# A change to a kernel

A Trainium2 kernel in raw Bass. Each change is traced through the code before it is run; then its result is given, and at the end why.

## The inputs

From the reference program:

~~~python
kernel_name = 'mk_adj_ffn_d1_adj_256_28a5c7'
~~~

The reference program's inputs, by name, type and shape:

~~~text
x: float32 [128, 128, 256]
adj: float32 [128, 128, 128]
L0_gnn_epsilon: float32 []
L0_gnn_W1: float32 [256, 1024]
L0_gnn_b1: float32 [1024]
L0_gnn_rms_weight: float32 [1024]
L0_gnn_W2: float32 [1024, 256]
L0_gnn_b2: float32 [256]
L0_ffn_router_w: float32 [8, 256]
L0_ffn_w1: float32 [8, 256, 256]
L0_ffn_b1: float32 [8, 256]
L0_ffn_w2: float32 [8, 256, 256]
L0_ffn_b2: float32 [8, 256]
~~~

## The kernel

This version passes the check below. Parts that the changes do not touch are left out, as marked.

~~~python
from contextlib import ExitStack
import concourse.bass as bass
from concourse import mybir
F32 = mybir.dt.float32
F32R = mybir.dt.float32r
U32 = mybir.dt.uint32
I32 = mybir.dt.int32
ALU = mybir.AluOpType
ACT = mybir.ActivationFunctionType
AX_X = mybir.AxisListType.X
P = 128
LN_EPS = 1e-5
RMS_EPS = 1e-6
MASKED = -3.0e38
CHUNK_GROUPS = (6, 6, 6, 6, 6, 2)
BS = 256
SCATTER_GROUPS = 3
TAIL_BLOCKS = 8
TAIL_COMBINE = 2
class Plan:
    def __init__(self, NG, NE, GB):
        self.NG = NG
# ... lines 23 to 74 left out
    def row_of(self, n):
        _, _, n0, nb = self.chunks[self.chunk_of[n]]
        k = n - n0
        even = (nb + 1 - n0 % 2) // 2
        if n % 2 == 0:
            return n0 + (k // 2 if n0 % 2 == 0 else (k - 1) // 2)
        return n0 + even + (k // 2 if n0 % 2 else (k - 1) // 2)
    def halves(self, c):
        _, _, n0, nb = self.chunks[c]
        return (nb + 1 - n0 % 2) // 2
    def at(self, table, it):
        return table.get(it, [])
    def late_out(self, it):
        before = self.at(self.run, it - 1)
        return before[-1] if before and it <= self.NG else None
    def turned_first(self, it):
        return [m for m in self.at(self.run, it)
                if m < 2 or self.avail[self.chunk_of[m]] > self.it_of[m - 2]]
    def turned_after(self, n):
        m = n + 2
        return m if m < self.blocks and self.avail[self.chunk_of[m]] <= self.it_of[n] else None
    def turned_in(self, m):
        return self.it_of[m] if m in self.turned_first(self.it_of[m]) else self.it_of[m - 2]
    def rows_first(self, it):
        return [m for m in range(self.blocks) if self.avail[self.chunk_of[m]] == it
                and (m < 2 or self.turned_in(m - 2) < it)]
    def rows_after(self, m):
        k = m + 2
        return k if k < self.blocks and self.avail[self.chunk_of[k]] <= self.turned_in(m) else None
    def first_weights(self, it):
        return [m for m in range(self.blocks) if self.avail[self.chunk_of[m]] == it
                and (m < 2 or self.it_of[m - 2] < it)]
    def first_weights_after(self, n):
        k = n + 2
        return k if k < self.blocks and self.avail[self.chunk_of[k]] <= self.it_of[n] else None
    def out_in(self, n):
        it = self.it_of[n]
        if self.at(self.run, it)[-1] == n:
            if it < self.NG:
                return it + 1
            return self.it_of[n + 1] if n + 1 < self.blocks else it
        return it
    def second_weights(self, it):
        return [m for m in range(self.blocks) if self.avail[self.chunk_of[m]] == it
                and (m < 2 or self.out_in(m - 2) < it)]
    def second_weights_after(self, n):
        k = n + 2
        return k if k < self.blocks and self.avail[self.chunk_of[k]] <= self.out_in(n) else None
    def outs_after(self, n):
        it = self.it_of[n]
        o = []
        if n > 0 and self.out_in(n - 1) == it and self.late_out(it) != n - 1:
            o.append(n - 1)
        if n == self.blocks - 1:
            o.append(n)
        return o
def gnn_moe_kernel(nc, x, adj, eps, W1, b1, rms_w, W2, b2, router_w, w1, eb1, w2, eb2, out):
    NB, N, D = x.shape
    H = W1.shape[1]
    NE = router_w.shape[0]
    GB = 4
    T = GB * N
    NG = NB // GB
    KC = D // P
    NJ = H // P
    NA = 3
    BT = BS // P
    assert (N, D, T, KC, BT) == (P, 256, 512, 2, 2)
    plan = Plan(NG, NE, GB)
    NBLK, NTM, NBM = plan.blocks, plan.nt_max, plan.nb_max
    ROWS_MAX = NBM * BS
    EXPERT_MAX = -(-NTM * P // BS)
    xs_dram = [nc.dram_tensor(f"xs{i}", [ROWS_MAX, D], F32, kind="Internal").ap() for i in range(2)]
    ys_dram = [nc.dram_tensor(f"ys{i}", [ROWS_MAX, D], F32, kind="Internal").ap() for i in range(2)]
    x2_dram = nc.dram_tensor("x2d", [NG, P, GB * D], F32, kind="Internal").ap()
    xn2_dram = nc.dram_tensor("xn2d", [NG, P, GB * D], F32, kind="Internal").ap()
    w1_dram = nc.dram_tensor("w1d", [NE, P, 2 * KC * D], F32, kind="Internal").ap()
    w2_dram = nc.dram_tensor("w2d", [NE, P, 2 * KC * D], F32, kind="Internal").ap()
    b2_dram = nc.dram_tensor("b2d", [NE, P, D], F32, kind="Internal").ap()
    with ExitStack() as ctx:
        def sb(name, shape, dt=F32):
            return ctx.enter_context(nc.sbuf_tensor(name, shape, dt))
# ... lines 157 to 161 left out
        before = sb("before", [P, P], F32R)
# ... lines 163 to 171 left out
        ROWS = 2 * NJ + 2 * KC * NE
# ... lines 173 to 176 left out
        wr = cols[:, 2 * NJ + KC * NE:ROWS].rearrange("p (k e) -> p k e", k=KC)
        b2_row = sb("b2_row", [P, D])
        c2_col = sb("c2_col", [P, KC])
        s0_col = sb("s0_col", [P, 1])
        bb = sb("bb", [P, NJ + 1])
        x_in = sb("x_in", [P, 3, GB, D])
        adj_in = sb("adj_in", [P, 2, GB, N])
        xn = sb("xn", [P, GB, D])
        quad = xn[:, :, :].rearrange("p b d -> p (b d)").rearrange("p (k t) -> p k t", k=KC)
        xn_hi, xn_lo = sb("xn_hi", [P, GB, D], F32R), sb("xn_lo", [P, GB, D], F32R)
        adjT_hi, adjT_lo = sb("adjT_hi", [P, GB, N], F32R), sb("adjT_lo", [P, GB, N], F32R)
        agg = sb("agg", [P, KC, T])
        agg_hi, agg_lo = sb("agg_hi", [P, KC, T], F32R), sb("agg_lo", [P, KC, T], F32R)
        y = sb("y", [P, NA, T])
        act_hi, act_lo = sb("act_hi", [P, NA, T], F32R), sb("act_lo", [P, NA, T], F32R)
        rb = sb("rb", [P, T])
        diag = sb("diag", [P, GB, N])
        x2 = sb("x2", [P, GB, D])
        xn2 = sb("xn2", [P, GB, D])
        xT = sb("xT", [P, KC, T])
# ... lines 197 to 208 left out
        bT_hi, bT_lo = sb("bT_hi", [P, 2, KC, BS], F32R), sb("bT_lo", [P, 2, KC, BS], F32R)
        gelu = sb("gelu", [P, KC, BS])
        gelu_hi, gelu_lo = sb("gelu_hi", [P, 2, KC, BS], F32R), sb("gelu_lo", [P, 2, KC, BS], F32R)
# ... lines 212 to 230 left out
        both = sb("both", [P, NE, NTM], F32R)
# ... lines 232 to 249 left out
        def bank(name):
            return ctx.enter_context(nc.psum_tensor(name, [P, 512], F32))
        A = [bank("A0"), bank("A1")]
        O = [bank("O0"), bank("O1")]
        X = [bank("X0"), bank("X1")]
        F = [bank("F0"), bank("F1")]
        S = {}
        def sem(name):
            S[name] = ctx.enter_context(nc.semaphore("s_" + name))
        for name in ["xl0", "xl1", "xl2", "adj0", "adj1", "small", "W1", "W2", "eb2", "eb_out", "ew0", "ew1", "ew_out0", "ew_out1", "zero",
                     "res_out", "norm_out", "stg0", "stg1", "stg2", "sc0", "sc1", "sc2", "rows0", "rows1",
                     "w1_0", "w1_1", "w2_0", "w2_1", "b2_0", "b2_1", "b2_row", "ys0", "ys1", "res0", "res1",
                     "yg0", "yg1", "yg2", "yg3", "out0", "out1"]:
            sem(name)
        for name in ["const", "turn", "setup", "hid", "prj", "adjT", "xT", "logit", "agg", "V", "ss", "rms", "rank",
                     "bH", "bY", "bT"]:
            sem(name)
        for name in ["rb", "adj_hi", "silu", "act_hi", "xn_hi", "xT_sb", "agg_sb", "gelu", "gelu_hi", "bT_hi", "tanh",
                     "W_hi", "W1T_a"]:
            sem(name)
        for name in ["ones", "cols", "gram", "W_lo", "W1T_v", "epsI", "diag", "x2", "st1", "ag1", "ve1", "st2n", "ag2", "ve2", "updown", "res",
                     "xn", "xn2", "y", "act_lo", "adj_lo", "xn_lo", "agg_hi", "agg_lo", "P", "ms1", "ms2",
                     "lg", "ra", "rc", "gelu_lo", "bT_lo", "yb", "part", "part2", "sum"]:
            sem(name)
        for name in ["pow1", "pow2", "powr", "xb", "eps"]:
            sem(name)
        CONST = 9 + 2 * len(chunk_tiles)
        RA, RA_GAP = 13, 11
        RC, RC_SLOT = 31, 20
        SMALL = 16 * 6
        def J(g, j):
            return g * NJ + j + 1
        def K(g, c):
            return g * KC + c + 1
        def uses(k, ring):
            return k // ring + 1
        def scattered(c):
            last = plan.chunks[c][0] + plan.chunks[c][1]
            return [16 * 2 * GB * len([g for g in range(last) if g % 3 == s]) for s in range(3)]
        def block_rows(dram, n):
            c = plan.chunk_of[n]
            k = plan.row_of(n) - plan.chunks[c][2]
            return dram[c % 2][k * BS:(k + 1) * BS, :].rearrange("(t p) d -> p t d", p=P)
        def burst(it):
            return len(plan.at(plan.run, it)) >= 4
        def out_bank(n):
            it = plan.out_in(n)
            last = plan.at(plan.run, min(it, NG))[-1]
            return (last - n) % 2
# ... lines 299 to 301 left out
            def load_x(g):
                sp.dma_start(x_in[:, g % 3, :, :], x[g * GB:(g + 1) * GB, :, :].rearrange("b n d -> n b d")).then_inc(S[f"xl{g % 3}"], 16)
            def load_adj(g):
                sp.dma_start(adj_in[:, g % 2, :, :], adj[g * GB:(g + 1) * GB, :, :].rearrange("b n m -> n b m")).then_inc(S[f"adj{g % 2}"], 16)
            def chunk_rows(n):
                for s, v in enumerate(scattered(plan.chunk_of[n])):
                    sp.wait_ge(S[f"sc{s}"], v)
            def load_rows(n):
                if n >= 2:
                    sp.wait_ge(S["bT"], n - 1)
                sp.dma_start(xb[:, n % 2, :, :], block_rows(xs_dram, n)).then_inc(S[f"rows{n % 2}"], 16)
            known = {}
            def know(n):
                if n is None or n in known:
                    return
                c = plan.chunk_of[n]
                if n < plan.chunks[c][2] + 2:
                    sp.wait_ge(S["rc"], RC * (c + 1))
                e = sp.value_load(expert_no[0:1, plan.row_of(n):plan.row_of(n) + 1], min_val=0, max_val=NE - 1)
                new = sp.value_load(fresh[0:1, plan.row_of(n):plan.row_of(n) + 1], min_val=0, max_val=1)
                known[n] = e, new
            def load_first(n):
                know(n)
                e, new = known[n]
                if n >= 2:
                    sp.wait_ge(S["bH"], n - 1)
                sp.dma_start(w1_in[:, n % 2, :, :, :].rearrange("p s k f -> p (s k f)").bitcast(F32).unsqueeze(1),
                             w1_dram[bass.ds(e, 1), :, :].rearrange("e p f -> p e f"), cond=new).then_inc(S[f"w1_{n % 2}"], 16)
            def load_second(n):
                know(n)
                e, new = known[n]
                if n >= 2:
                    sp.wait_ge(S["bY"], n - 1)
                sp.dma_start(w2_in[:, n % 2, :, :, :].rearrange("p s k f -> p (s k f)").bitcast(F32).unsqueeze(1),
                             w2_dram[bass.ds(e, 1), :, :].rearrange("e p f -> p e f"), cond=new).then_inc(S[f"w2_{n % 2}"], 16)
            def load_bias(n):
                know(n)
                e, new = known[n]
                if n >= 2:
                    sp.wait_ge(S["yb"], n - 1)
                sp.dma_start(b2_in[:, n % 2, :].unsqueeze(1),
                             b2_dram[bass.ds(e, 1), :, :].rearrange("e p f -> p e f"), cond=new).then_inc(S[f"b2_{n % 2}"], 16)
            def store_block(n):
                c = plan.chunk_of[n]
                if c >= 2 and n == plan.chunks[c][2]:
                    g_end = plan.chunks[c - 2][0] + plan.chunks[c - 2][1]
                    sp.wait_ge(S["sum"], g_end * GB)
                sp.wait_ge(S["yb"], n + 1)
                sp.dma_start(block_rows(ys_dram, n), yb[:, n % 2, :, :]).then_inc(S[f"ys{n % 2}"], 16)
                m = plan.second_weights_after(n)
                if m is not None:
                    load_bias(m)
            def after_out(n):
                m = plan.second_weights_after(n)
                if m is not None:
                    load_second(m)
            def after_turn(n):
                m = plan.rows_after(n)
                if m is not None:
                    load_rows(m)
# ... lines 362 to 371 left out
            def load_expert(e):
                sp.dma_start(ew_stage[:, e % 2, 0, :].rearrange("p (k f) -> p k f", k=KC),
                             w1[e].rearrange("(k p) f -> p k f", p=P)).then_inc(S[f"ew{e % 2}"], 16)
                sp.dma_start(ew_stage[:, e % 2, 1, :].rearrange("p (k f) -> p k f", k=KC),
                             w2[e].rearrange("(k p) f -> p k f", p=P)).then_inc(S[f"ew{e % 2}"], 16)
            def store_expert(e):
                sp.wait_ge(S["part"], 2 * e + 1)
                sp.dma_start(w1_dram[e], w1_in[:, e % 2, :, :, :].rearrange("p s k f -> p (s k f)").bitcast(F32)).then_inc(S[f"ew_out{e % 2}"], 16)
                sp.wait_ge(S["part"], 2 * e + 2)
                sp.dma_start(w2_dram[e], w2_in[:, e % 2, :, :, :].rearrange("p s k f -> p (s k f)").bitcast(F32)).then_inc(S[f"ew_out{e % 2}"], 16)
# ... lines 382 to 462 left out
        def _(pool):
# ... lines 464 to 479 left out
            def add_eps(g):
                if g < 2:
                    pool.wait_ge(S["epsI"], 1)
                pool.wait_ge(S[f"adj{g % 2}"], 16 * uses(g, 2))
                pool.tensor_tensor(adj_in[:, g % 2, :, :], adj_in[:, g % 2, :, :],
                                   eps_ident[:, :].unsqueeze(1).broadcast_to([P, GB, N]), ALU.add).then_inc(S["eps"], 1)
# ... lines 486 to 514 left out
            def body(it):
# ... lines 516 to 533 left out
                if n < NG:
                    pool.wait_ge(S["ms2"], n + 1)
                    pool.tensor_tensor(rrms[:, :], ms[:, 1, :], neg_half[:, :], ALU.pow).then_inc(S["powr"], 1)
                if burst(it):
# ... lines 538 to 543 left out
            def scatter_halves(it):
                return [(g, ts) for g in plan.at(plan.scatter, it) for ts in ((0, 1), (2, 3))]
            def power_of_sums(q):
                pool.wait_ge(S["ve2"], q + 1)
                pool.tensor_tensor(rstd[:, 1, :], var_eps[:, 1, :], neg_half[:, :], ALU.pow).then_inc(S["pow2"], 1)
            def power_of_rows(n):
                pool.wait_ge(S["ve1"], n + 1)
                pool.tensor_tensor(rstd[:, 0, :], var_eps[:, 0, :], neg_half[:, :], ALU.pow).then_inc(S["pow1"], 1)
# ... lines 552 to 556 left out
        def _(act):
            act.dma_start(eps_col[:, :], eps.partition_broadcast(P)).then_inc(S["small"], 16)
            act.dma_start(rows[0:NJ], b1.rearrange("(j p) -> j p", p=P)).then_inc(S["small"], 16)
            act.dma_start(rows[NJ:2 * NJ], rms_w.rearrange("(j p) -> j p", p=P)).then_inc(S["small"], 16)
            r0 = 2 * NJ
            act.dma_start(rows[r0:r0 + KC * NE], eb1.rearrange("e (k p) -> (e k) p", p=P)).then_inc(S["small"], 16)
# ... lines 563 to 565 left out
            def turn_high(m):
                act.wait_ge(S["bT"], m + 1)
                act.activation(bT_hi[:, m % 2, :, :].rearrange("p k s -> p (k s)"), F[0][:, :], ACT.Copy).then_inc(S["bT_hi"], 1)
            def split_W(n):
                src, dst = ((W1_stage, W1_hi), (W2_stage, W2_hi))[n]
                act.wait_ge(S[("W1", "W2")[n]], 16)
                act.activation(dst[:, :, :], src, ACT.Copy).then_inc(S["W_hi"], 1)
            def split_expert(e):
                act.wait_ge(S[f"ew{e % 2}"], 32 * (e // 2 + 1))
                if e >= 2:
                    act.wait_ge(S[f"ew_out{e % 2}"], 32 * (e // 2))
                for w, dst in enumerate((w1_in, w2_in)):
                    act.activation(dst[:, e % 2, 0, :, :].rearrange("p k f -> p (k f)"), ew_stage[:, e % 2, w, :], ACT.Copy).then_inc(S["W_hi"], 1)
            def copy_rms(g):
                act.wait_ge(S["rms"], g + 1)
                if g >= 1:
                    act.wait_ge(S["y"], J(g - 1, NJ - 1))
                act.activation(rb[:, :], X[1][:, :], ACT.Copy).then_inc(S["rb"], 1)
            def body(it):
                g, q, n = it, it - 1, it + 1
                gnn, nxt, prv = 0 <= it < NG, n < NG, 0 <= q < NG
                def silu(j):
                    act.wait_ge(S["y"], J(g, j))
                    act.activation(y[:, J(g, j) % NA, :], y[:, J(g, j) % NA, :], ACT.Silu, scale=rms_w_col[:, j:j + 1]).then_inc(S["silu"], 1)
                def high(j):
                    act.wait_ge(S["silu"], J(g, j))
                    if J(g, j) > NA:
                        act.wait_ge(S["prj"], J(g, j) - NA)
                    act.activation(act_hi[:, J(g, j) % NA, :], y[:, J(g, j) % NA, :], ACT.Copy).then_inc(S["act_hi"], 1)
                def copy_agg(c):
                    act.wait_ge(S["agg"], K(n, c))
                    act.activation(agg[:, c, :], X[c][:, :], ACT.Copy).then_inc(S["agg_sb"], 1)
                def copy_xT(c):
                    act.wait_ge(S["xT"], K(q, c))
                    if q >= 1:
                        act.wait_ge(S["logit"], q)
                    act.activation(xT[:, c, :], X[1 - c][:, :], ACT.Copy).then_inc(S["xT_sb"], 1)
                if gnn and not burst(g - 1):
                    copy_rms(g)
                if gnn:
                    silu(0)
                    high(0)
                if nxt:
                    act.wait_ge(S["adjT"], n + 1)
                    if n >= 1:
                        act.wait_ge(S["agg"], K(n - 1, KC - 1))
                    act.activation(adjT_hi[:, :, :].rearrange("p b n -> p (b n)"), X[0][:, :], ACT.Copy).then_inc(S["adj_hi"], 1)
                if gnn:
                    silu(1)
                    high(1)
                if prv:
                    copy_xT(0)
                if gnn:
                    silu(2)
                    high(2)
                if nxt:
                    act.wait_ge(S["xn"], GB * (n + 1))
                    if n >= 1:
                        act.wait_ge(S["agg"], K(n - 1, KC - 1))
                    act.activation(xn_hi[:, :, :], xn[:, :, :], ACT.Copy).then_inc(S["xn_hi"], 1)
                if gnn:
                    silu(3)
                    high(3)
                if prv:
                    copy_xT(1)
                if gnn:
                    silu(4)
                    high(4)
                    silu(5)
# ... lines 635 to 648 left out
                for k, m in enumerate(plan.at(plan.run, it)):
                    for f in range(KC):
# ... lines 651 to 655 left out
                        act.activation(gelu[:, f, :], F[1][:, f * BS:(f + 1) * BS], ACT.Gelu,
                                       bias=b1_of[:, f, plan.row_of(m):plan.row_of(m) + 1]).then_inc(S["gelu"], 1)
                    act.wait_ge(S["gelu"], 2 * m + 2)
                    if m >= 2:
                        act.wait_ge(S["bY"], m - 1)
                    act.activation(gelu_hi[:, m % 2, :, :], gelu[:, :, :], ACT.Copy).then_inc(S["gelu_hi"], 1)
                    t = plan.turned_after(m)
                    if t is not None:
# ... lines 664 to 667 left out
                if c is not None:
                    nt = plan.chunks[c][1] * GB
                    act.wait_ge(S["ra"], RA * c + RA_GAP)
                    act.activation(half_tanh[:, 0:nt], gap[:, 0:nt], ACT.Tanh, scale=0.5).then_inc(S["tanh"], 1)
            body_first = -1
            split_W(0)
            act.wait_ge(S["turn"], 3)
            for k in range(2):
                act.activation(W1T[:, 2 * k:2 * k + 2, :].rearrange("p j d -> p (j d)"), A[k][:, :], ACT.Copy).then_inc(S["W1T_a"], 1)
            body(body_first)
            split_W(1)
# ... lines 679 to 681 left out
        def _(dve):
# ... lines 683 to 688 left out
            def turn_low(m):
                dve.wait_ge(S["bT_hi"], m + 1)
                dve.tensor_tensor(bT_lo[:, m % 2, :, :].rearrange("p k s -> p (k s)"), F[0][:, :],
                                  bT_hi[:, m % 2, :, :].rearrange("p k s -> p (k s)").bitcast(F32), ALU.subtract).then_inc(S["bT_lo"], 1)
            def block_out(n, src):
                dve.wait_ge(S["bY"], n + 1)
                dve.wait_ge(S[f"b2_{n % 2}"], 16 * uses(n, 2))
                if n >= 2:
                    dve.wait_ge(S[f"ys{n % 2}"], 16 * (n // 2))
                dve.tensor_tensor(yb[:, n % 2, :, :], src[:, :].rearrange("p (t d) -> p t d", t=BT),
                                  b2_in[:, n % 2, :].unsqueeze(1).broadcast_to([P, BT, D]), ALU.add).then_inc(S["yb"], 1)
            def split_low(e):
                for w, dst in enumerate((w1_in, w2_in)):
                    dve.wait_ge(S["W_hi"], 2 + 2 * e + w + 1)
                    dve.tensor_tensor(dst[:, e % 2, 1, :, :].rearrange("p k f -> p (k f)"), ew_stage[:, e % 2, w, :],
                                      dst[:, e % 2, 0, :, :].rearrange("p k f -> p (k f)").bitcast(F32), ALU.subtract).then_inc(S["part"], 1)
            def combine(u):
                g, b = u // GB, u % GB
                if b == 0:
                    dve.wait_ge(S[f"res{g % 2}"], 16 * uses(g, 2))
                dve.wait_ge(S[f"yg{u % 4}"], 32 * uses(u, 4))
                dve.scalar_tensor_tensor(out=res[:, g % 2, b, :], in0=yg[:, u % 4, 0, :], scalar=weight[:, 0, u:u + 1],
                                         in1=res[:, g % 2, b, :], op0=ALU.mult, op1=ALU.add).then_inc(S["part2"], 1)
                dve.wait_ge(S["part2"], u + 1)
                dve.scalar_tensor_tensor(out=res[:, g % 2, b, :], in0=yg[:, u % 4, 1, :], scalar=weight[:, 1, u:u + 1],
                                         in1=res[:, g % 2, b, :], op0=ALU.mult, op1=ALU.add).then_inc(S["sum"], 1)
# ... lines 715 to 826 left out
            def row_stats(n):
                dve.wait_ge(S[f"xl{n % 3}"], 16 * uses(n, 3))
                for t in range(GB):
                    dve.bn_stats(stats[:, 0, t, :], x_in[:, n % 3, t, :]).then_inc(S["st1"], 1)
                dve.wait_ge(S["st1"], GB * (n + 1))
                for t in range(GB):
                    dve.bn_aggr(mean_var[:, 0, t, :], stats[:, 0, t, :]).then_inc(S["ag1"], 1)
                dve.wait_ge(S["ag1"], GB * (n + 1))
                dve.tensor_scalar(var_eps[:, 0, :], mean_var[:, 0, :, 1], LN_EPS, None, ALU.add).then_inc(S["ve1"], 1)
            def add_residual(q):
                dve.wait_ge(S["prj"], J(q, NJ - 1))
                dve.wait_ge(S["xb"], q + 1)
                if q >= 1:
                    dve.wait_ge(S["res_out"], 16 * q)
                for h in range(2):
                    dve.tensor_tensor(x2[:, 2 * h:2 * h + 2, :].rearrange("p b d -> p (b d)"), O[h][:, :],
                                      x_in[:, q % 3, 2 * h:2 * h + 2, :].rearrange("p b d -> p (b d)"), ALU.add).then_inc(S["x2"], 1)
            def sum_stats(q):
                for t in range(GB):
                    dve.wait_ge(S["x2"], 2 * q + t // 2 + 1)
                    dve.bn_stats(stats[:, 1, t, :], x2[:, t, :]).then_inc(S["st2n"], 1)
                dve.wait_ge(S["st2n"], GB * (q + 1))
                for t in range(GB):
                    dve.bn_aggr(mean_var[:, 1, t, :], stats[:, 1, t, :]).then_inc(S["ag2"], 1)
                dve.wait_ge(S["ag2"], GB * (q + 1))
                dve.tensor_scalar(var_eps[:, 1, :], mean_var[:, 1, :, 1], LN_EPS, None, ALU.add).then_inc(S["ve2"], 1)
            def square_form(n):
                for c in range(KC):
                    dve.wait_ge(S["V"], K(n, c))
                    dve.scalar_tensor_tensor(out=quad[:, c, :], in0=X[c][:, :], scalar=c2_col[:, c:c + 1], in1=agg[:, c, :],
                                             op0=ALU.add, op1=ALU.mult).then_inc(S["P"], 1)
            def mean_squares(n):
                dve.wait_ge(S["ss"], n + 1)
                dve.tensor_scalar(ms[:, 0, :], X[0][:, 0:GB], 1.0 / H, s0_col[:, 0:1], ALU.mult, ALU.add).then_inc(S["ms1"], 1)
                dve.wait_ge(S["ms1"], n + 1)
                if n >= 1:
                    dve.wait_ge(S["powr"], n)
                dve.tensor_scalar(ms[:, 1, :], ms[:, 0, :], 0.0, RMS_EPS, ALU.max, ALU.add).then_inc(S["ms2"], 1)
            def rms_diagonal(n):
                dve.wait_ge(S["powr"], n + 1)
                if n >= 1:
                    dve.wait_ge(S["rms"], n)
                dve.tensor_tensor(diag[:, :, :], ident[:, :].unsqueeze(1).broadcast_to([P, GB, N]),
                                  rrms[:, :].unsqueeze(2).broadcast_to([P, GB, N]), ALU.mult).then_inc(S["diag"], 1)
            def body(it):
# ... lines 872 to 876 left out
                def scaled(j):
                    dve.wait_ge(S["hid"], J(g, j))
                    if j == 0:
                        dve.wait_ge(S["rb"], g + 1)
                    if J(g, j) > NA:
                        dve.wait_ge(S["act_hi"], J(g, j) - NA)
                        dve.wait_ge(S["act_lo"], J(g, j) - NA)
                    dve.scalar_tensor_tensor(out=y[:, J(g, j) % NA, :], in0=A[j % 2][:, :], scalar=b1_col[:, j:j + 1], in1=rb[:, :],
                                             op0=ALU.add, op1=ALU.mult).then_inc(S["y"], 1)
                def low(j):
                    dve.wait_ge(S["act_hi"], J(g, j))
                    dve.tensor_tensor(act_lo[:, J(g, j) % NA, :], y[:, J(g, j) % NA, :], act_hi[:, J(g, j) % NA, :].bitcast(F32),
                                      ALU.subtract).then_inc(S["act_lo"], 1)
                if gnn and not burst(g - 1):
                    rms_diagonal(g)
# ... lines 892 to 894 left out
                    scaled(0)
                if late_n is not None:
                    block_out(late_n, F[1])
                if gnn:
                    scaled(1)
                if prv and not burst(q):
                    sum_stats(q)
                if gnn:
                    low(0)
                if nxt:
                    dve.wait_ge(S["adj_hi"], n + 1)
                    dve.tensor_tensor(adjT_lo[:, :, :].rearrange("p b n -> p (b n)"), X[0][:, :],
                                      adjT_hi[:, :, :].rearrange("p b n -> p (b n)").bitcast(F32), ALU.subtract).then_inc(S["adj_lo"], 1)
                if gnn:
                    scaled(2)
                    low(1)
                if prv:
                    dve.wait_ge(S["pow2"], q + 1)
                    if q >= 1:
                        dve.wait_ge(S["norm_out"], 16 * q)
                        dve.wait_ge(S["xT"], K(q - 1, KC - 1))
                    for t in range(GB):
                        dve.tensor_scalar(xn2[:, t, :], x2[:, t, :], mean_var[:, 1, t, 0:1], rstd[:, 1, t:t + 1],
                                          ALU.subtract, ALU.mult).then_inc(S["xn2"], 1)
                    dve.tensor_scalar(up[:, :], rstd[:, 1, :], 1.0, None, ALU.add).then_inc(S["updown"], 1)
                    dve.scalar_tensor_tensor(out=down[:, :], in0=mean_var[:, 1, :, 0], scalar=-1.0, in1=rstd[:, 1, :],
# ... lines 921 to 924 left out
                if nxt:
# ... lines 926 to 928 left out
                    for t in range(GB):
                        dve.tensor_scalar(xn[:, t, :], x_in[:, n % 3, t, :], mean_var[:, 0, t, 0:1], rstd[:, 0, t:t + 1],
                                          ALU.subtract, ALU.mult).then_inc(S["xn"], 1)
                if gnn:
                    scaled(4)
                    low(3)
                if prv:
                    dve.wait_ge(S["updown"], 2 * (q + 1))
                    dve.wait_ge(S["xn2"], GB * (q + 1))
                    for t in range(GB):
                        dve.tensor_scalar(x2[:, t, :], x2[:, t, :], up[:, t:t + 1], down[:, t:t + 1], ALU.mult, ALU.add).then_inc(S["res"], 1)
                if placed is not None:
                    place_slots(placed, 1)
                    place_slots(placed, 2)
                if nxt:
                    dve.wait_ge(S["xn_hi"], n + 1)
                    dve.tensor_tensor(xn_lo[:, :, :], xn[:, :, :], xn_hi[:, :, :].bitcast(F32), ALU.subtract).then_inc(S["xn_lo"], 1)
                if gnn:
                    scaled(5)
                    low(4)
                if placed is not None:
                    place_slots(placed, 3)
                    place_slots(placed, 4)
                if prv:
                    c = plan.chunk_of_group[q]
                    t0 = (q - plan.chunks[c][0]) * GB
# ... lines 955 to 970 left out
                    for u in units[:2]:
                        combine(u)
                    units = units[2:]
                if routed is not None:
                    route(routed, 2)
                if gnn:
                    low(7)
                if nxt:
                    for c in range(KC):
                        dve.wait_ge(S["agg_sb"], K(n, c))
                        if n >= 1 and c == 0:
                            dve.wait_ge(S["hid"], J(n - 1, NJ - 1))
                            dve.wait_ge(S["V"], 2 * n)
                        dve.tensor_copy(agg_hi[:, c, :], agg[:, c, :]).then_inc(S["agg_hi"], 1)
                        dve.wait_ge(S["agg_hi"], K(n, c))
                        dve.tensor_tensor(agg_lo[:, c, :], agg[:, c, :], agg_hi[:, c, :].bitcast(F32), ALU.subtract).then_inc(S["agg_lo"], 1)
                        if c == 0 and n + 1 < NG:
                            row_stats(n + 1)
                for m in plan.turned_first(it)[:1]:
                    turn_low(m)
                if nxt:
                    square_form(n)
                    if not burst(it):
                        mean_squares(n)
                for m in plan.turned_first(it)[1:]:
# ... lines 996 to 999 left out
                for k, m in enumerate(plan.at(plan.run, it)):
                    dve.wait_ge(S["gelu_hi"], m + 1)
                    if m >= 2:
                        dve.wait_ge(S["bY"], m - 1)
                    dve.tensor_tensor(gelu_lo[:, m % 2, :, :], gelu[:, :, :], gelu_hi[:, m % 2, :, :].bitcast(F32),
                                      ALU.subtract).then_inc(S["gelu_lo"], 1)
                    if k == 1 and nxt and burst(it):
                        mean_squares(n)
# ... lines 1008 to 1029 left out
            def setup_gram():
                dve.wait_ge(S["setup"], 1)
                dve.tensor_copy(gram, X[0][:, 0:3 * P]).then_inc(S["gram"], 1)
                dve.tensor_scalar(c2_col[:, :], X[1][:, 0:KC], 2.0, None, ALU.mult).then_inc(S["gram"], 1)
                dve.tensor_scalar(s0_col[:, :], X[1][:, KC:KC + 1], 1.0 / H, None, ALU.mult).then_inc(S["gram"], 1)
                dve.wait_ge(S["gram"], 1)
                dve.tensor_scalar(gram[:, P:2 * P], gram[:, P:2 * P], 2.0, None, ALU.mult).then_inc(S["gram"], 1)
                dve.wait_ge(S["gram"], 4)
                dve.tensor_copy(G_hi[:, :, :].rearrange("p b d -> p (b d)"), gram).then_inc(S["gram"], 1)
                dve.wait_ge(S["gram"], 5)
                dve.tensor_tensor(G_lo[:, :, :].rearrange("p b d -> p (b d)"), gram,
                                  G_hi[:, :, :].rearrange("p b d -> p (b d)").bitcast(F32), ALU.subtract).then_inc(S["gram"], 1)
            def split_W(n):
                src, hi, lo = ((W1_stage, W1_hi, W1_lo), (W2_stage, W2_hi, W2_lo))[n]
                dve.wait_ge(S["W_hi"], n + 1)
                dve.tensor_tensor(lo[:, :, :], src, hi[:, :, :].bitcast(F32), ALU.subtract).then_inc(S["W_lo"], 1)
            row_stats(0)
            dve.wait_ge(S["turn"], 1)
            dve.tensor_copy(cols[:, :], F[0][:, 0:ROWS]).then_inc(S["cols"], 1)
            dve.wait_ge(S["cols"], 1)
            dve.tensor_tensor(bb[:, 0:NJ], b1_col, b1_col, ALU.mult).then_inc(S["cols"], 1)
            dve.wait_ge(S["cols"], 2)
            dve.tensor_reduce(bb[:, NJ:NJ + 1], bb[:, 0:NJ], AX_X, ALU.add).then_inc(S["cols"], 1)
# ... lines 1053 to 1062 left out
        def _(pe):
            def three(dst, hi, lo, m_hi, m_lo, start, stop):
                pe.matmul(dst, hi, m_hi, start=start, stop=False, skip_group_check=True)
                pe.matmul(dst, hi, m_lo, start=False, stop=False, skip_group_check=True)
                return pe.matmul(dst, lo, m_hi, start=False, stop=stop, skip_group_check=True)
            def turn(m):
                pe.wait_ge(S[f"rows{m % 2}"], 16 * uses(m, 2))
                if m >= 1:
                    pe.wait_ge(S["bT_lo"], m)
                for c in range(KC):
                    for t in range(BT):
                        mm = pe.transpose(F[0][:, c * BS + t * P:c * BS + (t + 1) * P], xb[:, m % 2, t, c * P:(c + 1) * P], ident[:, :])
                mm.then_inc(S["bT"], 1)
            def block_hidden(m):
                pe.wait_ge(S[f"w1_{m % 2}"], 16 * uses(m, 2))
                pe.wait_ge(S["bT_lo"], m + 1)
                if m >= 1:
                    pe.wait_ge(S["gelu"], 2 * m)
                    it = plan.it_of[m]
                    if plan.late_out(it) == m - 1:
                        pe.wait_ge(S["yb"], m)
                for f in range(KC):
                    fs = slice(f * P, (f + 1) * P)
                    for c in range(KC):
                        mm = three(F[1][:, f * BS:(f + 1) * BS], w1_in[:, m % 2, 0, c, fs], w1_in[:, m % 2, 1, c, fs],
                                   bT_hi[:, m % 2, c, :], bT_lo[:, m % 2, c, :], c == 0, c == KC - 1)
                mm.then_inc(S["bH"], 1)
            def block_out(m, dst, first):
                pe.wait_ge(S[f"w2_{m % 2}"], 16 * uses(m, 2))
                pe.wait_ge(S["gelu_lo"], m + 1)
                if not first and m >= 2:
                    pe.wait_ge(S["yb"], m - 1)
                for t in range(BT):
                    ts = slice(t * P, (t + 1) * P)
                    for f in range(KC):
                        mm = three(dst[:, t * D:(t + 1) * D], gelu_hi[:, m % 2, f, ts], gelu_lo[:, m % 2, f, ts],
                                   w2_in[:, m % 2, 0, f, :], w2_in[:, m % 2, 1, f, :], f == 0, f == KC - 1)
                mm.then_inc(S["bY"], 1)
            def body(it):
                g, q, n = it, it - 1, it + 1
                gnn, nxt, prv = 0 <= it < NG, n < NG, 0 <= q < NG
                late_n = plan.late_out(it)
                def hidden(j):
                    if j == 0:
                        pe.wait_ge(S["agg_lo"], K(g, KC - 1))
                        if g == 0:
                            pe.wait_ge(S["W_lo"], 1)
                    if j >= 2:
                        pe.wait_ge(S["y"], J(g, j - 2))
                    elif g >= 1:
                        pe.wait_ge(S["y"], J(g - 1, NJ - 2 + j))
                        ran = plan.at(plan.run, it - 1)
                        if ran:
                            pe.wait_ge(S["yb"], ran[-1] - 1 + j)
                    js = slice(j * P, (j + 1) * P)
                    for c in range(KC):
                        mm = three(A[j % 2][:, :], W1_hi[:, c, js], W1_lo[:, c, js], agg_hi[:, c, :], agg_lo[:, c, :], c == 0, c == KC - 1)
                    mm.then_inc(S["hid"], 1)
                def project(j):
                    pe.wait_ge(S["act_lo"], J(g, j))
                    if j == 0:
                        if g >= 1:
# ... lines 1125 to 1128 left out
                    for h in range(2):
                        for t in range(2):
                            ts = slice((2 * h + t) * P, (2 * h + t + 1) * P)
                            mm = three(O[h][:, t * D:(t + 1) * D], act_hi[:, a, ts], act_lo[:, a, ts], W2_hi[:, j, :], W2_lo[:, j, :],
                                       j == 0 and t == 0, j == NJ - 1)
                    mm.then_inc(S["prj"], 1)
                def adjacency():
                    pe.wait_ge(S["eps"], n + 1)
                    if n >= 1:
                        pe.wait_ge(S["ms1"], n)
                    for b in range(GB):
                        mm = pe.transpose(X[0][:, b * P:(b + 1) * P], adj_in[:, n % 2, b, :], ident[:, :])
                    mm.then_inc(S["adjT"], 1)
                def aggregate(c):
                    if c == 0:
                        pe.wait_ge(S["xn_lo"], n + 1)
                        pe.wait_ge(S["adj_lo"], n + 1)
                        if prv:
                            pe.wait_ge(S["xT_sb"], K(q, 1))
                    else:
                        if prv:
                            pe.wait_ge(S["lg"], q + 1)
                        elif gnn:
                            pe.wait_ge(S["rb"], g + 1)
                    cs = slice(c * P, (c + 1) * P)
                    for b in range(GB):
                        mm = three(X[c][:, b * N:(b + 1) * N], xn_hi[:, b, cs], xn_lo[:, b, cs], adjT_hi[:, b, :], adjT_lo[:, b, :], True, True)
                    mm.then_inc(S["agg"], 1)
                def gram_rows(c):
                    if c == 0:
                        pe.wait_ge(S["agg_lo"], K(n, KC - 1))
                        three(X[0][:, :], G_hi[:, 0, :], G_lo[:, 0, :], agg_hi[:, 0, :], agg_lo[:, 0, :], True, False)
                        mm = three(X[0][:, :], G_hi[:, 1, :], G_lo[:, 1, :], agg_hi[:, 1, :], agg_lo[:, 1, :], False, True)
                    else:
                        mm = three(X[1][:, :], G_hi[:, 2, :], G_lo[:, 2, :], agg_hi[:, 1, :], agg_lo[:, 1, :], True, True)
                    mm.then_inc(S["V"], 1)
                def sum_squares():
                    pe.wait_ge(S["P"], K(n, KC - 1))
                    for t in range(GB):
                        for c in range(KC):
                            mm = pe.matmul(X[0][:, t:t + 1], quad[:, c, t * P:(t + 1) * P], ones[:, 0:1], start=c == 0, stop=c == KC - 1,
                                           skip_group_check=True)
                    mm.then_inc(S["ss"], 1)
                def tokens(c):
                    if c == 0:
                        pe.wait_ge(S["xn2"], GB * (q + 1))
                        if gnn:
                            pe.wait_ge(S["rb"], g + 1)
                        else:
                            pe.wait_ge(S["P"], K(q, 1))
                    else:
                        if nxt:
                            pe.wait_ge(S["adj_lo"], n + 1)
                        else:
                            pe.wait_ge(S["ms1"], NG)
                    for t in range(GB):
                        mm = pe.transpose(X[1 - c][:, t * P:(t + 1) * P], xn2[:, t, c * P:(c + 1) * P], ident[:, :])
                    mm.then_inc(S["xT"], 1)
                def logits():
                    pe.wait_ge(S["xT_sb"], K(q, 1))
                    for t in range(GB):
                        for c in range(KC):
                            mm = pe.matmul(X[1][:, t * NE:(t + 1) * NE], xT[:, c, t * P:(t + 1) * P], wr[:, c, :], start=c == 0, stop=c == KC - 1,
                                           skip_group_check=True)
                    mm.then_inc(S["logit"], 1)
                def rms_rows(g):
                    pe.wait_ge(S["diag"], g + 1)
                    placed = plan.route.get(g - 1)
                    if placed is not None and not burst(g - 1):
                        pe.wait_ge(S["rc"], RC * placed + 1)
                    pe.matmul(X[1][:, :], ones[:, :], diag[:, :, :].rearrange("p b n -> p (b n)"), start=True, stop=True).then_inc(S["rms"], 1)
                def count(c):
                    nt = plan.chunks[c][1] * GB
                    pe.wait_ge(S["ra"], RA * (c + 1))
                    if nxt:
                        pe.wait_ge(S["P"], K(n, 1))
                        if burst(it):
                            pe.wait_ge(S["rb"], n + 1)
                    if c == 0:
                        pe.wait_ge(S["ones"], 3)
                    pe.matmul(X[1][:, 0:NE * nt], before[:, :], both[:, :, 0:nt], start=True, stop=True, skip_group_check=True)
                    pe.matmul(X[1][:, NE * nt:2 * NE * nt], ones_r[:, :], both[:, :, 0:nt], start=True, stop=True,
                              skip_group_check=True).then_inc(S["rank"], 1)
                if gnn:
                    hidden(0)
# ... lines 1214 to 1305 left out
_INS = ['x', 'adj', 'L0_gnn_epsilon', 'L0_gnn_W1', 'L0_gnn_b1', 'L0_gnn_rms_weight', 'L0_gnn_W2', 'L0_gnn_b2',
        'L0_ffn_router_w', 'L0_ffn_w1', 'L0_ffn_b1', 'L0_ffn_w2', 'L0_ffn_b2']
_OUTS = [((128, 128, 256), 'float32')]
def kernel(**inputs):
# ... lines 1310 to 1315 left out
    for name in _INS:
# ... lines 1317 to 1320 left out
        args.append(nc.dram_tensor(f"in_{name}_dram", a.shape, _mybir.dt.from_np(a.dtype), kind="ExternalInput").ap())
    for i, (shape, dtype) in enumerate(_OUTS):
        dt = _mybir.dt.from_np(_np.dtype(dtype))
        args.append(nc.dram_tensor(f"out_{i}_dram", shape, dt, kind="ExternalOutput").ap())
# ... lines 1325 to 1329 left out
~~~

## The check

Each version is built for the chip and then run in the instruction-level simulator with its race detector on. The run must end, and the outputs must be finite and agree with the reference within bounds. A version can fail by a data race, a semaphore race, a deadlock, NaN or inf, wrong values, a read of memory that it has not written, or a refusal by the build. The simulator fills memory that was never written with NaN and refuses most reads of bytes that still belong to an earlier tile.

## Change 1, to the kernel above

~~~diff
--- before.py
+++ after.py
@@ -183,8 +183,7 @@
         adj_in = sb("adj_in", [P, 2, GB, N])
         xn = sb("xn", [P, GB, D])
         quad = xn[:, :, :].rearrange("p b d -> p (b d)").rearrange("p (k t) -> p k t", k=KC)
-        xn_hi, xn_lo = sb("xn_hi", [P, GB, D], F32R), sb("xn_lo", [P, GB, D], F32R)
-        adjT_hi, adjT_lo = sb("adjT_hi", [P, GB, N], F32R), sb("adjT_lo", [P, GB, N], F32R)
+        adjT = sb("adjT", [P, GB, N])
         agg = sb("agg", [P, KC, T])
         agg_hi, agg_lo = sb("agg_hi", [P, KC, T], F32R), sb("agg_lo", [P, KC, T], F32R)
         y = sb("y", [P, NA, T])
@@ -264,11 +263,11 @@
         for name in ["const", "turn", "setup", "hid", "prj", "adjT", "xT", "logit", "agg", "V", "ss", "rms", "rank",
                      "bH", "bY", "bT"]:
             sem(name)
-        for name in ["rb", "adj_hi", "silu", "act_hi", "xn_hi", "xT_sb", "agg_sb", "gelu", "gelu_hi", "bT_hi", "tanh",
+        for name in ["rb", "adj_sb", "silu", "act_hi", "xT_sb", "agg_hi", "agg_sb", "gelu", "gelu_hi", "bT_hi", "tanh",
                      "W_hi", "W1T_a"]:
             sem(name)
         for name in ["ones", "cols", "gram", "W_lo", "W1T_v", "epsI", "diag", "x2", "st1", "ag1", "ve1", "st2n", "ag2", "ve2", "updown", "res",
-                     "xn", "xn2", "y", "act_lo", "adj_lo", "xn_lo", "agg_hi", "agg_lo", "P", "ms1", "ms2",
+                     "xn", "xn2", "y", "act_lo", "agg_lo", "P", "ms1", "ms2",
                      "lg", "ra", "rc", "gelu_lo", "bT_lo", "yb", "part", "part2", "sum"]:
             sem(name)
         for name in ["pow1", "pow2", "powr", "xb", "eps"]:
@@ -594,6 +593,8 @@
                     act.activation(act_hi[:, J(g, j) % NA, :], y[:, J(g, j) % NA, :], ACT.Copy).then_inc(S["act_hi"], 1)
                 def copy_agg(c):
                     act.wait_ge(S["agg"], K(n, c))
+                    act.activation(agg_hi[:, c, :], X[c][:, :], ACT.Copy).then_inc(S["agg_hi"], 1)
+                    act.wait_ge(S["agg_lo"], K(n, c))
                     act.activation(agg[:, c, :], X[c][:, :], ACT.Copy).then_inc(S["agg_sb"], 1)
                 def copy_xT(c):
                     act.wait_ge(S["xT"], K(q, c))
@@ -609,7 +610,7 @@
                     act.wait_ge(S["adjT"], n + 1)
                     if n >= 1:
                         act.wait_ge(S["agg"], K(n - 1, KC - 1))
-                    act.activation(adjT_hi[:, :, :].rearrange("p b n -> p (b n)"), X[0][:, :], ACT.Copy).then_inc(S["adj_hi"], 1)
+                    act.activation(adjT[:, :, :].rearrange("p b n -> p (b n)"), X[0][:, :], ACT.Copy).then_inc(S["adj_sb"], 1)
                 if gnn:
                     silu(1)
                     high(1)
@@ -618,11 +619,6 @@
                 if gnn:
                     silu(2)
                     high(2)
-                if nxt:
-                    act.wait_ge(S["xn"], GB * (n + 1))
-                    if n >= 1:
-                        act.wait_ge(S["agg"], K(n - 1, KC - 1))
-                    act.activation(xn_hi[:, :, :], xn[:, :, :], ACT.Copy).then_inc(S["xn_hi"], 1)
                 if gnn:
                     silu(3)
                     high(3)
@@ -853,6 +849,7 @@
             def square_form(n):
                 for c in range(KC):
                     dve.wait_ge(S["V"], K(n, c))
+                    dve.wait_ge(S["agg_sb"], K(n, c))
                     dve.scalar_tensor_tensor(out=quad[:, c, :], in0=X[c][:, :], scalar=c2_col[:, c:c + 1], in1=agg[:, c, :],
                                              op0=ALU.add, op1=ALU.mult).then_inc(S["P"], 1)
             def mean_squares(n):
@@ -901,10 +898,6 @@
                     sum_stats(q)
                 if gnn:
                     low(0)
-                if nxt:
-                    dve.wait_ge(S["adj_hi"], n + 1)
-                    dve.tensor_tensor(adjT_lo[:, :, :].rearrange("p b n -> p (b n)"), X[0][:, :],
-                                      adjT_hi[:, :, :].rearrange("p b n -> p (b n)").bitcast(F32), ALU.subtract).then_inc(S["adj_lo"], 1)
                 if gnn:
                     scaled(2)
                     low(1)
@@ -940,9 +933,6 @@
                 if placed is not None:
                     place_slots(placed, 1)
                     place_slots(placed, 2)
-                if nxt:
-                    dve.wait_ge(S["xn_hi"], n + 1)
-                    dve.tensor_tensor(xn_lo[:, :, :], xn[:, :, :], xn_hi[:, :, :].bitcast(F32), ALU.subtract).then_inc(S["xn_lo"], 1)
                 if gnn:
                     scaled(5)
                     low(4)
@@ -977,13 +967,8 @@
                     low(7)
                 if nxt:
                     for c in range(KC):
-                        dve.wait_ge(S["agg_sb"], K(n, c))
-                        if n >= 1 and c == 0:
-                            dve.wait_ge(S["hid"], J(n - 1, NJ - 1))
-                            dve.wait_ge(S["V"], 2 * n)
-                        dve.tensor_copy(agg_hi[:, c, :], agg[:, c, :]).then_inc(S["agg_hi"], 1)
                         dve.wait_ge(S["agg_hi"], K(n, c))
-                        dve.tensor_tensor(agg_lo[:, c, :], agg[:, c, :], agg_hi[:, c, :].bitcast(F32), ALU.subtract).then_inc(S["agg_lo"], 1)
+                        dve.tensor_tensor(agg_lo[:, c, :], X[c][:, :], agg_hi[:, c, :].bitcast(F32), ALU.subtract).then_inc(S["agg_lo"], 1)
                         if c == 0 and n + 1 < NG:
                             row_stats(n + 1)
                 for m in plan.turned_first(it)[:1]:
@@ -1141,8 +1126,8 @@
                     mm.then_inc(S["adjT"], 1)
                 def aggregate(c):
                     if c == 0:
-                        pe.wait_ge(S["xn_lo"], n + 1)
-                        pe.wait_ge(S["adj_lo"], n + 1)
+                        pe.wait_ge(S["xn"], GB * (n + 1))
+                        pe.wait_ge(S["adj_sb"], n + 1)
                         if prv:
                             pe.wait_ge(S["xT_sb"], K(q, 1))
                     else:
@@ -1152,14 +1137,16 @@
                             pe.wait_ge(S["rb"], g + 1)
                     cs = slice(c * P, (c + 1) * P)
                     for b in range(GB):
-                        mm = three(X[c][:, b * N:(b + 1) * N], xn_hi[:, b, cs], xn_lo[:, b, cs], adjT_hi[:, b, :], adjT_lo[:, b, :], True, True)
+                        mm = pe.matmul(X[c][:, b * N:(b + 1) * N], xn[:, b, cs], adjT[:, b, :], start=True, stop=True, skip_group_check=True)
                     mm.then_inc(S["agg"], 1)
                 def gram_rows(c):
                     if c == 0:
                         pe.wait_ge(S["agg_lo"], K(n, KC - 1))
+                        pe.wait_ge(S["agg_sb"], K(n, 0))
                         three(X[0][:, :], G_hi[:, 0, :], G_lo[:, 0, :], agg_hi[:, 0, :], agg_lo[:, 0, :], True, False)
                         mm = three(X[0][:, :], G_hi[:, 1, :], G_lo[:, 1, :], agg_hi[:, 1, :], agg_lo[:, 1, :], False, True)
                     else:
+                        pe.wait_ge(S["agg_sb"], K(n, 1))
                         mm = three(X[1][:, :], G_hi[:, 2, :], G_lo[:, 2, :], agg_hi[:, 1, :], agg_lo[:, 1, :], True, True)
                     mm.then_inc(S["V"], 1)
                 def sum_squares():
@@ -1178,7 +1165,7 @@
                             pe.wait_ge(S["P"], K(q, 1))
                     else:
                         if nxt:
-                            pe.wait_ge(S["adj_lo"], n + 1)
+                            pe.wait_ge(S["adj_sb"], n + 1)
                         else:
                             pe.wait_ge(S["ms1"], NG)
                     for t in range(GB):
~~~

### Trace

1. Hunks in order.
- Buffers: `xn_hi`, `xn_lo`, `adjT_hi`, `adjT_lo` go and F32 `adjT` [P, GB, N] comes.
- Semaphores: `adj_hi`, `xn_hi`, `adj_lo`, `xn_lo` go, `adj_sb` comes, and `agg_hi` moves to the scalar list.
- ACT `copy_agg`: writes `agg_hi` from X[c], waits `agg_lo`, then writes `agg`.
- ACT adjacency copy: now writes `adjT` and increments `adj_sb`.
- ACT: the `xn_hi` copy and its two waits go.
- DVE `square_form`: gains a wait on `agg_sb`.
- DVE: the `adjT_lo` and `xn_lo` subtractions go.
- DVE aggregate split: the `agg_hi` copy and its waits on `agg_sb`, `hid` and `V` go; `agg_lo` now reads X[c].
- PE `aggregate`: waits `xn` and `adj_sb`, and does one fp32 matmul per b.
- PE `gram_rows`: gains `agg_sb` waits. `tokens(1)` waits `adj_sb`.

2. Are the new operands legal? `pe.matmul(X[c][:, b*N:(b+1)*N], xn[:, b, cs], adjT[:, b, :], start=True, stop=True, ...)` has both operands F32 at [128, 128] and a 128-column output inside one 2 KiB bank. The pair is not mixed with F32R. The passing `sum_squares` already multiplies the F32 tile `quad` by `ones`. Four b writes fill disjoint columns, each a complete product. A later start clears only written bits, not data, and nothing accumulates afterwards, so all four survive. The values should be at least as exact as the three-product split.

3. Who writes `adjT` and `xn` before the read? ACT writes all GB*N = 512 elements of `adjT`, increment n+1, and PE waits `adj_sb` n+1. DVE writes four slices of `xn`, and PE waits GB*(n+1): 4 at n=0, 8 at n=1, 4*NG at the last. Each counter has one producer engine, and the threshold covers all four slices.

4. Can `adjT` be overwritten under PE? For n=1, ACT waits `agg` K(0,1)=2, the end of both aggregates of group 0. At n=0 there is no earlier reader. Closed by the retained `act.wait_ge(S["agg"], K(n - 1, KC - 1))`.

5. PE now reads `xn` itself, and `quad` aliases it. Can `square_form(n)` overwrite `xn` during aggregation? It first waits `V` K(n,c). `gram_rows` was issued after it had waited for `agg_lo` K(n,1), which follows `agg_hi` K(n,1), which follows `agg` K(n,1). Both aggregates are therefore done at the first `quad` write. For the next `xn` write, DVE has passed `dve.wait_ge(S["ss"], n + 1)` in `mean_squares(n)`, called at the end of the body or within the burst. That orders the `quad` reads too.

6. X[0] after the adjacency transpose: the removed DVE subtraction was its second reader. Only the ACT copy remains. `tokens(1)` writes X[0] after `adj_sb` n+1, and `aggregate(0)` waits `adj_sb` as well as `xT_sb` K(q,1) when prv holds. At n=0 neither q nor tokens exists, and `adj_sb` 1 is enough. No PSUM overlap remains in this stretch.

7. X[c] during the split, n=0, c=0. `agg`=1, and ACT reads X[0] into `agg_hi`, giving 1. DVE waits `agg_hi` 1, reads X[0], and `agg_lo`=1. ACT waits `agg_lo` 1 and reads X[0] again, giving `agg_sb`=1. The ACT and DVE reads cannot meet; the Trainium skill's PSUM page counts two reads by different engines on one bank and quadrant as a collision, so this handshake matters. c=1 repeats on X[1] with value 2; at n=1 the values are 3 and 4.

8. Does PE reuse X[c] too early? `gram_rows(0)` waits `agg_lo` K(n,1) and `agg_sb` K(n,0), so X[0] has been read three times. `gram_rows(1)` waits `agg_sb` K(n,1) before it writes X[1]. `sum_squares` waits P for both columns. `count` waits P when nxt, and `rms_rows` waits `diag`, which follows `powr`, `ms2` and `ss`. X[1] is protected.

9. Is `agg` complete for `square_form`, and safe to overwrite? The read is covered by `dve.wait_ge(S["agg_sb"], K(n, c))`. The next write by ACT follows `agg_lo` K(n+1,c), which DVE issues after `square_form(n)`. DVE completion of that read is also implied: PE `sum_squares(n)` waited P, DVE then waited `ss`. Both directions are tied.

10. The removed `dve.wait_ge(S["hid"], J(n - 1, NJ - 1))` protected `agg_hi` from hidden(7) of group n-1. For `agg_lo`, `scaled(7)` precedes on DVE and waits `hid` J(g,7), with `low(7)` then waiting on its result chain, so that write stays ordered. For `agg_hi` the writer is ACT, which waits only `agg` K(n,c) in `copy_agg`. If aggregate(c) is issued after hidden(7), its increment proves hidden(7) done, because the skill's TensorE page has matmuls complete in program order. If ACT has already issued silu(7), its wait on `y` J(g,7) proves `hid` J(g,7) as well. Otherwise there is a write against reads. PE lines 1214 to 1305 and ACT lines 635 to 648 are left out.

11. What do the printed waits suggest about that order? hidden(7) waits y(5). `aggregate(1)` waits `lg` q+1, produced in the part of DVE after `scaled(5)` and `low(4)`, so hidden(7) is ready earlier than aggregate(1). `aggregate(0)` is less constrained: `xn` completes before `scaled(4)`. This suggests late aggregation but does not settle it for c=0. The other removed wait, `V` 2n, is covered: `gram_rows(n-1)` preceded `sum_squares(n-1)`, and PE's next body starts later.

12. Does the new ACT wait form a cycle? ACT stalls at `agg_lo` K(n,0). DVE reaches that subtraction only after `low(7)`, which waits `act_hi` J(g,7), an ACT product. Trip it=-1 has gnn false and no cycle. At it=0, a call of `copy_agg(0)` before `high(7)` would hang; a call after it completes. The calls lie in 635 to 648, so the printed code does not show which. Once past `low(7)`, DVE computes `agg_lo` for c=0, runs `row_stats(n+1)` on a slot whose old x2 use is finished, then waits `agg_hi` K(n,1), which ACT supplies after `agg_sb` K(n,0). At it=NG-1, nxt is false and none of this runs.

13. Block work: DVE `turn_low` follows the aggregate loop, and ACT's gelu work follows its turns. The new ACT wait depends on no `bT_lo`. PE's new waits depend only on `agg_sb`, one ACT instruction after `agg_lo`. No further cycle appears.

14. Do removed names survive? All printed uses of `adj_lo`, `xn_lo`, `xn_hi` and `adj_hi` have been changed. SBUF demand falls by three tiles' worth, so space is no matter.

15. Weighing: the PSUM handshakes, aliases and counts close. The riskiest new access is ACT's write of `agg_hi`, ordered by `act.wait_ge(S["agg"], K(n, c))` if aggregation follows hidden(7); the unseen ACT lines decide whether ACT has already issued `high(7)`. With DVE placing the split after `low(7)` and the careful added waits, the forecast leans to a pass, with deadlock as the main alternative.

Verdict before the run: it passes the check (chance of passing: 66 in 100).

### Result

The version passed the check. It also gave the right result on a Trainium2 chip.

## Why change 1 passed

A near version failed with a data race:

~~~text
PsumBankConflict: PSUM bank conflict (core 0): DVE READ(X0) and the earlier Activation READ(X0) both use PSUM bank 4, partitions 0-31, and nothing orders them: the earlier instruction is Activation instruction #12 and engine DVE is only synchronized with Activation instructions through #11.
Prior Instruction I-10898 : ACT Activation out=[dt.float32@agg_set:[[1024, 128], [1, 512]]] in=[dt.float32@X0_set:[[512, 128], [1, 512]], 0, 1, 0] func=ActivationFunctionType.Copy  update:S[s_agg_sb]++1
[cut]
~~~

From that version to this one:

~~~diff
--- before.py
+++ after.py
@@ -595,4 +595,5 @@
                     act.wait_ge(S["agg"], K(n, c))
                     act.activation(agg_hi[:, c, :], X[c][:, :], ACT.Copy).then_inc(S["agg_hi"], 1)
+                    act.wait_ge(S["agg_lo"], K(n, c))
                     act.activation(agg[:, c, :], X[c][:, :], ACT.Copy).then_inc(S["agg_sb"], 1)
                 def copy_xT(c):
~~~

In the new split both engines read one bank: ACT copies X[c] to `agg_hi` and again to `agg`, while DVE computes `agg_lo` from `X[c][:, :]`. DVE's `dve.wait_ge(S["agg_hi"], K(n, c))` orders its read after ACT's first read only. `act.wait_ge(S["agg_lo"], K(n, c))` holds ACT's second read until DVE's has completed.

The near version differs only by lacking that line. Its message names exactly this pair: DVE READ(X0) against Activation instruction #12, whose output is `agg` with an update of `s_agg_sb`, while DVE is synchronized only through #11, which is likely the `agg_hi` copy.

The deciding rule stands in the message and in the Trainium skill's PSUM page: two engines may not access one bank and quadrant at once, and a ScalarE read with a VectorE read counts. Before the change ACT read X[c] once and DVE worked from `agg` in SBUF. Later PE overwrites of X[0] and X[1] are held by the added `agg_sb` waits in `gram_rows`.

The chip run also gave the right result.

The trace in hindsight. The forecast was right. Step 7 decided it: it walks the first read, the DVE read and the second read, and names the two-reader collision. False: step 13, "PE's new waits depend only on `agg_sb`"; `aggregate` also newly waits on `xn` and `adj_sb`, and `tokens(1)` on `adj_sb`. Neither closes a cycle in the passing run.

Steps 10, 11 and 12 rested on left-out call sites. The pass settles that the checked program has no hang from `copy_agg` preceding `high(7)`, and that the simulator finds ACT's `agg_hi` write ordered after hidden(7). Which unseen line orders that write is still not shown.

To carry over. When a split moves from an SBUF copy to reading a PSUM bank directly from both ScalarE and VectorE, check that every pair of their reads of that bank is ordered, including a second read by the engine that went first.
